# A change to a kernel

A Trainium2 kernel in raw Bass. Each change is traced through the code before it is run; then its result is given, and at the end why.

## The inputs

From the reference program:

~~~python
kernel_name = 'mk_flamingo_gated_d1_seqx_r4_f06d11'
~~~

The reference program's inputs, by name, type and shape:

~~~text
x: float32 [128, 128, 256]
ctx_768: float32 [128, 128, 192]
mask_BxS2_bf1: bool [128, 128]
g_xattn: float32 [1]
g_ffn: float32 [1]
L0_xattn_Wq: float32 [256, 256]
L0_xattn_Wk: float32 [192, 256]
L0_xattn_Wv: float32 [192, 256]
L0_xattn_Wo: float32 [256, 256]
L0_ffn_W1: float32 [1024, 256]
L0_ffn_b1: float32 [1024]
L0_ffn_W2: float32 [256, 1024]
L0_ffn_b2: float32 [256]
~~~

## The kernel

This version passes the check below. Parts that the changes do not touch are left out, as marked.

~~~python
from contextlib import ExitStack
import concourse.bass as bass
from concourse import mybir
F32 = mybir.dt.float32
F16 = mybir.dt.float16
BF16 = mybir.dt.bfloat16
I32 = mybir.dt.int32
U8 = mybir.dt.uint8
ACT = mybir.ActivationFunctionType
ALU = mybir.AluOpType
AX = mybir.AxisListType
HEADS = 16
# ... lines 13 to 16 left out
class Group:
    def __init__(self, half, parity):
        self.half, self.parity = half, parity
    def after(self, k):
        s = self.parity + k
        return Group(self.half + s // 2, s % 2)
# ... lines 23 to 25 left out
    def batch(self, b):
        return self.half * 4 + (2 * self.parity + b)
def bass_gated_cross_attention_ternary_ffn(
    nc: bass.Bass, x, ctx_in, mask, g_xattn, g_ffn, wq, wk, wv, wo, w1, b1, w2, b2, out
):
    B, S, D = x.shape
    C = ctx_in.shape[2]
    FF = w1.shape[0]
# ... lines 34 to 40 stand in the diff
    UNITS = HEADS // UH
    VC = 2 * HD + 1
    VH = HD + 1
    FB = FF // P
    QB = 4
    NQ = B // QB
    SCALE = float(HD) ** -0.5
    HR = 3 * HD
    SR = HR + 2
# ... lines 50 to 56 stand in the diff
    with ExitStack() as top:
        def sem(name):
            return top.enter_context(nc.semaphore(name))
        def sb(name, shape, dt, where=top):
            return where.enter_context(nc.sbuf_tensor(name, shape, dt))
        xres = sb("xres", [P, B, D], F32)
        ident = sb("ident", [P, P], F32)
        ident16 = sb("ident16", [P, P], F16)
        ones = sb("ones", [P, P], F32)
        gates = sb("gates", [P, 4], F32)
        stats = sb("stats", [P, QB, 6], F32)
        meanvar = sb("meanvar", [P, QB, 2], F32)
# ... lines 69 to 105 stand in the diff
        w2_raw = sb("w2_raw", [P, KD, FF], F32, two)
        w_neg = sb("w_neg", [P, FB * D], F16, two)
        w1_t = sb("w1_t", [P, FB, D], F16, two)
        w2_t = sb("w2_t", [P, KD, FF], F16, two)
        w1T = sb("w1T", [P, KD, FF], F16, two)
        w2T = sb("w2T", [P, FB, D], F16, two)
        b1_sb = sb("b1_sb", [P, FB], F32, two)
        b2_sb = sb("b2_sb", [P, D], F32, two)
        b2g = sb("b2g", [P, D], F32, two)
        yln = sb("yln", [P, QB, D], F32, two)
        y16 = [sb(f"y16_{p}", [P, 2, KD, QB * S], F16, two) for p in range(2)]
        hid = [sb(f"hid{p}", [P, QB * S], F32, two) for p in range(HBUF)]
        hidl = [sb(f"hidl{p}", [P, QB * S], F16, two) for p in range(HBUF)]
        ystage = [sb(f"ystage{p}", [P, QB, D], F32, two) for p in range(2)]
        two.close()
        bank = [top.enter_context(nc.psum_tensor(f"bank{i}", [P, 512], F32)) for i in range(8)]
        tr_bank, pj_bank = bank[0], bank[1]
# ... lines 123 to 126 left out
        weights_in = sem("weights_in")
        patterns_set = sem("patterns_set")
        mask_in = sem("mask_in")
        mask_f32 = sem("mask_f32")
        mask_transposed = sem("mask_transposed")
        mask_copied = sem("mask_copied")
        mask_counted = sem("mask_counted")
# ... lines 134 to 159 stand in the diff
        w_transposed, wT_copied = sem("w_transposed"), sem("wT_copied")
        b2_scaled = sem("b2_scaled")
        y_step, y_ready, y_done = sem("y_step"), sem("y_ready"), sem("y_done")
        y_transposed, y_high, y_split = sem("y_transposed"), sem("y_high"), sem("y_split")
        biased = sem("biased")
# ... lines 165 to 168 left out
        def move_parts(sp, g, b, parts, src, dst, moved):
            for i, part in enumerate(parts):
                sp.dma_start(dst[g.parity][i * HD:(i + 1) * HD, b], src[:, part, b]).then_inc(moved[b], 16)
        def move_heads(sp, g, b, split, free):
            if free is not None:
                sp.wait_ge(scored, free)
            sp.wait_ge(q_split, split)
            move_parts(sp, g, b, (0, 1, 0), q16[g.parity], q_rows, q_moved)
            sp.wait_ge(k_split, split)
            move_parts(sp, g, b, (0, 0, 1), k16, k_rows, k_moved)
# ... lines 179 to 183 left out
        def load_ctx(sp, g):
            sp.dma_start(ctx_sb[g.parity][:], ctx_v[:, bass.ds(g.batch(0), 2), :]).then_inc(
                ctx_loaded[g.parity], 16)
        def sp_group(sp, g, left):
            first = isinstance(g.half, int) and g.n == 0
            def held(value):
                return value if isinstance(value, int) else sp.snap(value)
            split1, split2 = held(g.n + 2), held(g.n + 3)
            scored_before = None if first else held(2 * UNITS * g.n)
            scored_b0 = held((g.n + 3) * (2 * UNITS) - 5 * UNITS)
            max_b1, max_b0 = held(g.batch(1) + 1), held(g.batch(0) + 3)
# ... lines 195 to 198 left out
            if left >= 3:
                sp.wait_ge(ctx_transposed, split1)
                load_ctx(sp, g.after(3))
            if left >= 1:
                move_heads(sp, g.after(1), 1, split1, scored_before)
            move_max(sp, g, 1, max_b1)
            if left >= 2:
                move_heads(sp, g.after(2), 0, split2, scored_b0)
            if left >= 1:
                move_max(sp, g.after(1), 0, max_b0)
        def transpose_x(pe, g, tr_free):
            for busy in tr_free:
                pe.wait_ge(*busy)
            pe.wait_ge(ln_done, 2 * (g.n + 1))
            for k in range(KD):
                for b in range(2):
# ... lines 215 to 252 stand in the diff
            n = g.batch(b) * UNITS + u
            if not (isinstance(n, int) and n < 2):
                pe.wait_ge(max_taken, n - 1)
            if u == 0:
                pe.wait_ge(k_moved[b], 16 * 3 * (g.n + 1))
                pe.wait_ge(q_moved[b], 16 * 3 * (g.n + 1))
            for c in range(UH):
                last = pe.matmul(sm_bank[u % 2][:, c * S:(c + 1) * S],
                                 q_rows[g.parity][0:HD, b, u * UH + c, :],
                                 k_rows[g.parity][0:HD, b, u * UH + c, :], start=True, stop=True)
            last.then_inc(rough_scored, 1)
        def transpose_max(pe, g, b, tr_free):
            for busy in tr_free:
                pe.wait_ge(*busy)
            n = g.batch(b)
            pe.wait_ge(max_split, n + 1)
            pe.transpose(tr_bank[0:2 * HEADS, 0:S // 2].bitcast(F16), smax16[:, b, :],
                         ident16[:]).then_inc(max_transposed, 1)
            return [(maxT_copied, n + 1)]
        def scores(pe, g, b, u):
            n = g.batch(b) * UNITS + u
            if u == 0:
                pe.wait_ge(max_moved[b], 16 * (g.n + 1))
            if not (isinstance(n, int) and n < 2):
                pe.wait_ge(exp_done, n - 1)
            for c in range(UH):
                last = pe.matmul(st_bank[u % 2][:, c * S:(c + 1) * S],
                                 k_rows[g.parity][0:SR, b, u * UH + c, :],
                                 q_rows[g.parity][0:SR, b, u * UH + c, :], start=True, stop=True)
            last.then_inc(scored, 1)
        def weigh(pe, g, b, u):
            n = g.batch(b)
# ... lines 285 to 288 left out
            if u == 0 and not (isinstance(n, int) and n < 2):
                pe.wait_ge(norm_done, n - 1)
            for c in range(UH):
                h = u * UH + c
                o = pv_bank[b][:, h * VH:(h + 1) * VH]
                high = prob[u][:].bitcast(BF16)[:, 2 * c * S + 1:2 * (c + 1) * S:2]
                low = probl[u][:, c * S:(c + 1) * S]
                vh, vl = v16[g.parity][:, b, h, 0:VH], v16[g.parity][:, b, h, VH:VC]
                pe.matmul(o, high, vh, start=(h == 0), stop=False, skip_group_check=True)
                pe.matmul(o[:, 0:HD], high, vl, start=False, stop=False, skip_group_check=True)
                pe.matmul(o, low, vh, start=False, stop=False, skip_group_check=True)
                last = pe.matmul(o[:, 0:HD], low, vl, start=False, stop=(h == HEADS - 1), skip_group_check=True)
            last.then_inc(weighed, 1)
        def transpose_attn(pe, n, b, tr_free):
            for busy in tr_free:
                pe.wait_ge(*busy)
            pe.wait_ge(norm_done, n + 1)
            for k in range(KD):
# ... lines 307 to 320 stand in the diff
            pe.wait_ge(consts_set, NC_SETS)
            pe.wait_ge(mask_f32, 1)
            pe.transpose(st_bank[0][:, 0:B], maskT, ident[:]).then_inc(mask_transposed, 1)
            pe.wait_ge(mask_copied, 1)
            pe.matmul(st_bank[1][:, 0:B], ones[:], vmask[:], start=True, stop=True).then_inc(mask_counted, 1)
# ... lines 326 to 333 stand in the diff
            pe.wait_ge(q_split, 1)
            for m in range(KD):
                project_k(pe, g0, m)
            tr = transpose_x(pe, g1, tr)
            pe.wait_ge(k_split, 1)
            for b in range(2):
                project_v(pe, g0, b)
            tr = transpose_ctx(pe, g1, tr)
            pe.wait_ge(v_split, 1)
            for m in range(KD):
                project_q(pe, g1, m)
            tr = transpose_x(pe, g0.after(2), tr)
            for u in range(2):
                rough_scores(pe, g0, 0, u)
            pe.wait_ge(q_split, 2)
            project_k(pe, g1, 0)
            for u in range(2, UNITS):
                rough_scores(pe, g0, 0, u)
            project_k(pe, g1, 1)
            transpose_max(pe, g0, 0, tr)
            for u in range(2):
                rough_scores(pe, g0, 1, u)
        def pe_group(pe, g, left):
            first = isinstance(g.half, int) and g.n == 0
            before, g1, g2 = g.after(-1), g.after(1), g.after(2)
            tr = [(maxT_copied, 1)] if first else []
# ... lines 360 to 384 left out
            if left >= 2:
                pe.wait_ge(q_split, g.n + 3)
# ... lines 387 to 394 left out
            if left >= 1:
                rough_scores(pe, g1, 0, 3)
            scores(pe, g, 1, 1)
            weigh(pe, g, 0, 3)
            if left >= 3:
                tr = transpose_x(pe, g.after(3), tr)
            if left >= 1:
                rough_scores(pe, g1, 1, 0)
            scores(pe, g, 1, 2)
            weigh(pe, g, 1, 0)
            if left >= 1:
                tr = transpose_max(pe, g1, 0, tr)
                if left >= 2:
                    pe.wait_ge(k_split, g.n + 3)
                else:
                    pe.wait_ge(v_split, g.n + 1)
                project_v(pe, g1, 0)
            if left >= 1:
                rough_scores(pe, g1, 1, 1)
            scores(pe, g, 1, 3)
            weigh(pe, g, 1, 1)
            tr = transpose_attn(pe, g.batch(0), 0, tr)
            if left >= 1:
                project_v(pe, g1, 1)
            if left == 0:
                tr = project_out(pe, g.batch(0), tr)
                for u in range(2, UNITS):
# ... lines 422 to 427 stand in the diff
                act.wait_ge(x_transposed, g.n)
            for b in range(2):
                r = 2 * g.parity + b
                act.activation(xln[:, b, :], row_of(g.batch(b)), ACT.Identity, bias=norm[:, 1, r:r + 1],
                               scale=norm[:, 0, r:r + 1]).then_inc(ln_done, 1)
        def copy_xT(act, g):
# ... lines 434 to 460 stand in the diff
                act.wait_ge(weighed, 2 * UNITS * (g.n - 1))
            act.wait_ge(masks_picked, g.n + 1)
            for b in range(2):
                last = act.activation(v16[g.parity][:, b, :, 0:HD],
                                      pj_bank[:, b * D:(b + 1) * D].rearrange("p (h d) -> p h d", h=HEADS),
                                      ACT.Identity, bias=0.0, scale=masks[g.parity][:, b:b + 1])
            last.then_inc(v_high, 1)
        def copy_maxT(act, g, b):
            n = g.batch(b)
            act.wait_ge(max_transposed, n + 1)
            if not (isinstance(g.half, int) and g.n == 0):
                act.wait_ge(max_moved[b], 16 * g.n)
            act.copy(smaxT[b][:],
                     tr_bank[0:2 * HEADS, 0:S // 2].bitcast(F16)).then_inc(maxT_copied, 1)
        def exponentials(act, g, b, u):
            n = g.batch(b) * UNITS + u
            act.wait_ge(scored, n + 1)
            if not (isinstance(n, int) and n < UNITS):
                act.wait_ge(weighed, n - (UNITS - 1))
            act.activation(prob[u][:], st_bank[u % 2][:], ACT.Exp, bias=0.0,
                           scale=masks[g.parity][:, 2 + b:3 + b]).then_inc(exp_done, 1)
        def copy_attnT(act, n):
# ... lines 483 to 495 stand in the diff
            high_k(act, g0)
            copy_xT(act, g1)
            high_v(act, g0)
            copy_ctxT(act, g1)
            apply_x(act, g0.after(2))
            high_q(act, g1)
            copy_xT(act, g0.after(2))
            copy_maxT(act, g0, 0)
            high_k(act, g1)
        def act_group(act, g, left):
            first = isinstance(g.half, int) and g.n == 0
            g1, g2, g3 = g.after(1), g.after(2), g.after(3)
            exponentials(act, g, 0, 0)
            exponentials(act, g, 0, 1)
            if left >= 2:
                copy_ctxT(act, g2)
                high_q(act, g2)
# ... lines 513 to 515 left out
            if not first:
                copy_attnT(act, g.batch(0) - 1)
            if left >= 3:
                apply_x(act, g3)
            if left >= 2:
                high_k(act, g2)
# ... lines 522 to 534 left out
        def ln_part(dve, i, rows, step, base, ready):
# ... lines 536 to 545 left out
            elif i == 2:
                dve.tensor_scalar(half, meanvar[:, :, 1], EPS, -0.5, ALU.add, ALU.mult)
                last = dve.tensor_scalar(t, meanvar[:, :, 1], EPS, None, ALU.add)
            elif i == 3:
                last = dve.tensor_scalar(y.bitcast(I32), t.bitcast(I32), -0.5, RSQRT_SEED, ALU.mult, ALU.add)
            elif i == LN_PARTS - 1:
                dve.scalar_tensor_tensor(norm[:, 1, :], meanvar[:, :, 0], -1.0, norm[:, 0, :], ALU.mult,
                                         ALU.mult).then_inc(ready, 1)
                return
            elif i % 3 == 1:
                last = dve.tensor_tensor(t, y, y, ALU.mult)
            elif i % 3 == 2:
                last = dve.tensor_tensor(t, t, half, ALU.mult)
            else:
                last = dve.scalar_tensor_tensor(norm[:, 0, :] if i == LN_PARTS - 2 else y, t, 1.5, y, ALU.add,
                                                ALU.mult)
            last.then_inc(step, 1)
        def row_of(batch):
            return xres[:, bass.ds(batch, 1), :].rearrange("p o d -> p (o d)")
        def norm_x(dve, half, parts):
            for i in parts:
                if i == 0:
                    dve.wait_ge(x_in, 16 * (half + 1))
                if i == LN_PARTS - 2 and not (isinstance(half, int) and half == 0):
# ... lines 570 to 586 stand in the diff
            for c, source in ((0, vmask), (2, escale)):
                last = pool.tensor_tensor(masks[g.parity][:, c:c + 2], source[:, bass.ds(g.batch(0), 2)],
                                          ones[:, 0:2], ALU.mult)
# ... lines 590 to 596 stand in the diff
            dve.wait_ge(v_high, g.n + 1)
            for b in range(2):
                last = dve.scalar_tensor_tensor(
                    v16[g.parity][:, b, :, VH:VC],
                    pj_bank[:, b * D:(b + 1) * D].rearrange("p (h d) -> p h d", h=HEADS),
                    masks[g.parity][:, b:b + 1], v16[g.parity][:, b, :, 0:HD], ALU.mult, ALU.subtract)
            last.then_inc(v_split, 1)
        def take_max(dve, g, b, u):
            n = g.batch(b) * UNITS + u
            dve.wait_ge(rough_scored, n + 1)
            dve.tensor_reduce(smax[:, b, u * UH:(u + 1) * UH],
                              sm_bank[u % 2][:].rearrange("p (h j) -> p h j", h=UH), AX.X,
                              ALU.max).then_inc(max_taken, 1)
        def round_max(dve, g, b):
            n = g.batch(b)
            dve.wait_ge(max_taken, (n + 1) * UNITS)
            dve.tensor_scalar(smax16[:, b, 0:HEADS], smax[:, b, :], 1.0 / MAX_UNIT, None,
                              ALU.mult).then_inc(max_rounded, 1)
        def low_max(dve, g, b):
            n = g.batch(b)
            dve.wait_ge(max_rounded, n + 1)
            dve.scalar_tensor_tensor(smax16[:, b, HEADS:2 * HEADS], smax[:, b, :], 1.0 / MAX_UNIT,
                                     smax16[:, b, 0:HEADS], ALU.mult, ALU.subtract).then_inc(max_split, 1)
        def pv_of(b):
            return pv_bank[b][:, 0:HEADS * VH].rearrange("p (h c) -> p h c", h=HEADS)
        def sum_weighed(dve, n, b):
            dve.wait_ge(weighed, (n + 1) * UNITS)
            if not (isinstance(n, int) and n < 2):
                dve.wait_ge(attn_transposed, n - 1)
            dve.reciprocal(rsum[:, b, :], pv_of(b)[:, :, HD]).then_inc(norm_read, 1)
        def normalise(dve, n, b):
            dve.wait_ge(norm_read, n + 1)
            dve.tensor_tensor(attn[b][:], pv_of(b)[:, :, 0:HD],
                              rsum[:, b, :].unsqueeze(2).to_broadcast([P, HEADS, HD]),
# ... lines 631 to 639 stand in the diff
            g0, g1 = Group(0, 0), Group(0, 1)
# ... lines 641 to 668 stand in the diff
            low_max(dve, g0, 0)
            low_k(dve, g1)
            for u in range(2):
                take_max(dve, g0, 1, u)
        def dve_group(dve, g, left):
            first = isinstance(g.half, int) and g.n == 0
            g1, g2 = g.after(1), g.after(2)
            def norm(i):
                if left == 0:
                    norm_y(dve, Group(0, 0), (i,))
# ... lines 679 to 684 stand in the diff
            norm(1)
            take_max(dve, g, 1, 3)
            round_max(dve, g, 1)
            norm(2)
            low_max(dve, g, 1)
            norm(3)
            if not first:
                sum_weighed(dve, g.batch(0) - 1, 1)
                norm(4)
                normalise(dve, g.batch(0) - 1, 1)
# ... lines 695 to 700 stand in the diff
                take_max(dve, g1, 0, 0)
            norm(6)
# ... lines 703 to 708 stand in the diff
            if left >= 2:
                low_k(dve, g2)
            norm(9)
            if not first:
                add_attention(dve, g.batch(0) - 1)
            norm(10)
            if left >= 1:
                take_max(dve, g1, 0, 3)
                round_max(dve, g1, 0)
                norm(11)
# ... lines 719 to 724 stand in the diff
            if left >= 1:
                take_max(dve, g1, 1, 0)
            norm(13)
            if left >= 1:
# ... lines 729 to 739 stand in the diff
            pool.wait_ge(exp_done, n + 1)
            pool.tensor_tensor(probl[u][:], prob[u][:], prob[u][:].bitcast(BF16)[:, 1::2],
                               ALU.subtract).then_inc(prob_split, 1)
        def pool_group(pool, g, left):
            for b in range(2):
                for u in range(UNITS):
                    low_prob(pool, g, b, u)
                    if b == 1 and u == 0 and left >= 1:
                        pick_masks(pool, g.after(1))
# ... lines 749 to 761 left out
        def sum_weights(dve, i):
            dve.wait_ge(ffn_in, 16 * 2)
            dve.tensor_reduce(wstat[:, i:i + 1], (w1_raw, w2_raw)[i][:].rearrange("p a b -> p (a b)"), AX.X,
                              ALU.add, apply_absolute_value=True).then_inc(w_step, 1)
        def thresholds(dve):
# ... lines 767 to 770 left out
            dve.tensor_scalar(wstat[:, 4:6], wstat[:, 2:4], -1.0, None, ALU.mult).then_inc(w_step, 1)
            dve.wait_ge(w_step, 4)
        def make_ternary(dve, i):
            raw, tern = ((w1_raw, w1_t), (w2_raw, w2_t))[i]
# ... lines 775 to 779 left out
            dve.scalar_tensor_tensor(tern[:].rearrange("p a b -> p (a b)"), flat, wstat[:, 2 + i:3 + i],
                                     w_neg[:], ALU.is_gt, ALU.subtract).then_inc(w_ternary, 1)
        def scale_b2(dve):
            dve.wait_ge(ffn_b2_in, 16)
            dve.tensor_scalar(b2g[:], b2_sb[:], gate_f, None, ALU.mult).then_inc(b2_scaled, 1)
        def prepare_weights_pe(pe):
            pe.wait_ge(w_step, 2)
            pe.matmul(h_bank[0][:, 0:2], ones[:], wstat[:, 0:2], start=True, stop=True).then_inc(w_summed, 1)
# ... lines 788 to 805 left out
        def prepare_weights_act(act):
            flat = [w1T[:, k, :] for k in range(KD)] + [
                w2T[:, 4 * q:4 * q + 4, :].rearrange("p f d -> p (f d)") for q in range(FB // 4)]
            for q, dst in enumerate(flat):
                act.wait_ge(w_transposed, q + 1)
                act.copy(dst, y_bank[0][q % 2][:].bitcast(F16)).then_inc(wT_copied, 1)
# ... lines 812 to 815 left out
        def norm_y(dve, g, parts):
            for i in parts:
                if i == LN_PARTS - 2:
                    if isinstance(g.half, int) and g.n == 0:
                        dve.wait_ge(ln_done, B)
                    else:
                        dve.wait_ge(y_done, QB * g.n)
                rows = [row_of(g.n * QB + b) for b in range(QB)] if i == 0 else ()
                ln_part(dve, i, rows, y_step, g.n * (LN_PARTS - 1), y_ready)
        def apply_y(act, g, batches):
            act.wait_ge(y_ready, g.n + 1)
            if not (isinstance(g.half, int) and g.n == 0):
                act.wait_ge(y_transposed, KD * g.n)
            for b in batches:
                act.activation(yln[:, b, :], row_of(g.n * QB + b), ACT.Identity, bias=norm[:, 1, b:b + 1],
                               scale=norm[:, 0, b:b + 1]).then_inc(y_done, 1)
        def transpose_y(pe, g):
            pe.wait_ge(y_done, QB * (g.n + 1))
            for k in range(KD):
                if not (isinstance(g.half, int) and g.n == 0):
                    pe.wait_ge(y_split, KD * g.n)
# ... lines 837 to 839 left out
        def high_y(act, g):
            for k in range(KD):
                act.wait_ge(y_transposed, KD * g.n + (k + 1))
                if k == 0 and not (isinstance(g.half, int) and g.n < 2):
                    act.wait_ge(h_made, FB * (g.n - 1))
                act.copy(y16[g.parity][:, 0, k, :], yt_bank[k][:]).then_inc(y_high, 1)
        def low_y(dve, g):
            for k in range(KD):
                dve.wait_ge(y_high, KD * g.n + (k + 1))
                dve.tensor_tensor(y16[g.parity][:, 1, k, :], yt_bank[k][:], y16[g.parity][:, 0, k, :],
                                  ALU.subtract).then_inc(y_split, 1)
        def hidden(pe, g, f):
            n = g.n * FB + f
            if f == 0:
                pe.wait_ge(y_split, KD * (g.n + 1))
# ... lines 855 to 863 left out
        def gelu(act, g, f):
            n = g.n * FB + f
            act.wait_ge(h_made, n + 1)
            if not (isinstance(n, int) and n < HBUF):
                act.wait_ge(h_used, n - (HBUF - 1))
            act.activation(hid[f % HBUF][:], h_bank[f % 2][:], ACT.Gelu, bias=b1_sb[:, f:f + 1]).then_inc(gelu_done, 1)
        def low_h(dve, g, f):
            n = g.n * FB + f
            dve.wait_ge(gelu_done, n + 1)
            dve.tensor_tensor(hidl[f % HBUF][:], hid[f % HBUF][:], hid[f % HBUF][:].bitcast(BF16)[:, 1::2],
                              ALU.subtract).then_inc(h_split, 1)
# ... lines 875 to 886 left out
        def pe_step(pe, g, left):
            first = isinstance(g.half, int) and g.n == 0
# ... lines 889 to 902 left out
        def act_step(act, g, left):
            first = isinstance(g.half, int) and g.n == 0
# ... lines 905 to 911 left out
        def add_y(dve, g, batches):
            dve.wait_ge(h_used, FB * (g.n + 1))
# ... lines 914 to 916 left out
            for b in batches:
                o = y_bank[g.parity][b // 2][:, (b % 2) * D:(b % 2 + 1) * D]
                dve.scalar_tensor_tensor(ystage[g.parity][:, b, :], o, gate_f,
                                         xres[:, bass.ds(g.n * QB + b, 1), :].rearrange("p o d -> p (o d)"),
                                         ALU.mult, ALU.add).then_inc(y_added, 1)
        def dve_step(dve, g, left):
            first = isinstance(g.half, int) and g.n == 0
            for f in range(FB):
                low_h(dve, g, f)
                if f < 4 and left >= 1:
                    norm_y(dve, g.after(1), (range(0, 2), range(2, 6), range(6, 10), range(10, LN_PARTS))[f])
                if f in (4, 5) and not first:
                    add_y(dve, g.after(-1), range((f - 4) * QB // 2, (f - 3) * QB // 2))
                if f == FB - 2 and left >= 1:
                    low_y(dve, g.after(1))
            if left == 0:
                add_y(dve, g, range(QB))
        def pool_step(pool, g, left):
            pool.wait_ge(y_done, QB * (g.n + 1))
            rows = xres[:, bass.ds(g.n * QB, QB), :]
            pool.tensor_tensor(rows, rows, b2g[:].unsqueeze(1).to_broadcast([P, QB, D]), ALU.add).then_inc(biased, 1)
        def sp_step(sp, g, left):
            sp.wait_ge(y_added, QB * (g.n + 1))
            sp.dma_start(out_v[:, bass.ds(g.n * QB, QB), :], ystage[g.parity][:]).then_inc(y_out[g.parity], 16)
        block = top.enter_context(nc.Block())
        @block.sync
        def _(sp):
            sp.dma_start(escale[:].bitcast(U8)[:, 0:S], mask).then_inc(mask_in, 16)
# ... lines 945 to 955 stand in the diff
            sp.wait_ge(ln_ready, 1)
            load_x(sp, 1)
            sp.wait_ge(ctx_transposed, 1)
            load_ctx(sp, Group(1, 0))
            sp.wait_ge(k_rows_set, 2)
# ... lines 961 to 971 left out
            sp.wait_ge(x1_done, B)
            with nc.allow_non_contiguous_dma(reason="1024 biases, one a row"):
# ... lines 974 to 979 left out
        def _(pool):
            pool.memset(ident[:], 0.0).then_inc(consts_set, 1)
# ... lines 982 to 985 left out
            pool.tensor_copy(ident16[:], ident[:]).then_inc(consts_set, 1)
# ... lines 987 to 1004 left out
        def _(act):
            act_first(act)
            over_groups(act, act_group, 2)
            act.wait_ge(x1_done, B)
# ... lines 1009 to 1013 left out
        def _(dve):
            dve_first(dve)
            over_groups(dve, dve_group, 2)
            dve.wait_ge(x1_done, B)
# ... lines 1018 to 1044 left out
~~~

## The check

Each version is built for the chip and then run in the instruction-level simulator with its race detector on. The run must end, and the outputs must be finite and agree with the reference within bounds. A version can fail by a data race, a semaphore race, a deadlock, NaN or inf, wrong values, a read of memory that it has not written, or a refusal by the build. The simulator fills memory that was never written with NaN and refuses most reads of bytes that still belong to an earlier tile.

## Change 1, to the kernel above

~~~diff
--- before.py
+++ after.py
@@ -34,7 +34,8 @@
     P = 128
     HD = D // HEADS
     KD = D // P
-    C1 = C - P
+    CK = C // 2
+    WS = 64.0
     T = 2 * S
     NG = B // 2
     UH = 4
@@ -50,7 +51,7 @@
     MAX_UNIT = 64.0
     LAG = 2
     HBUF = 4
-    assert S == P and D == KD * P and 0 < C1 <= P and UH * S == 512 and B % 8 == 0 and FB % HBUF == 0
+    assert S == P and D == KD * P and CK <= P and C == 2 * CK and UH * S == 512 and B % 8 == 0 and FB % HBUF == 0
     x_v = x.rearrange("b s d -> s b d")
     out_v = out.rearrange("b s d -> s b d")
     ctx_v = ctx_in.rearrange("b s c -> s b c")
@@ -69,37 +70,40 @@
         rstd = sb("rstd", [P, 3, QB], F32)
         norm = sb("norm", [P, 2, QB], F32)
         wstat = sb("wstat", [P, 8], F32)
-        gate_x, gate_f = gates[:, 2:3], gates[:, 3:4]
+        gate_xw, gate_f = gates[:, 0:1], gates[:, 3:4]
         one = ExitStack()
         q_rows, k_rows = [None] * 2, [None] * 2
         for p in range(2):
             q_rows[p] = sb(f"q_rows{p}", [SR, 2, HEADS, S], F16, one)
             k_rows[p] = sb(f"k_rows{p}", [64, 2, HEADS, S], F16, one)
-        wq_sb = sb("wq_sb", [P, KD, D], F32, one)
-        wk_sb = sb("wk_sb", [P, 2, D], F32, one)
-        wv_sb = sb("wv_sb", [P, 2, D], F32, one)
-        wo_sb = sb("wo_sb", [P, KD, D], F32, one)
+        wq16 = sb("wq16", [P, 2, KD, D], F16, one)
+        wk16 = sb("wk16", [CK, 2, 2, D], F16, one)
+        wv16 = sb("wv16", [CK, 2, 2, D], F16, one)
+        wo16 = sb("wo16", [P, 2, KD, D], F16, one)
+        vone = sb("vone", [P, HEADS], F32, one)
         vmask = sb("vmask", [P, B], F32, one)
         escale = sb("escale", [P, B], F32, one)
         masks = [sb(f"masks{p}", [P, 4], F32, one) for p in range(2)]
         ctx_sb = [sb(f"ctx_sb{p}", [P, 2, C], F32, one) for p in range(2)]
         xln = sb("xln", [P, 2, D], F32, one)
-        xlnT = sb("xlnT", [P, KD, T], F32, one)
-        ctxT = [sb(f"ctxT{p}", [P, 2, T], F32, one) for p in range(2)]
+        xT16 = sb("xT16", [P, 2, KD, T], F16, one)
+        ctxT16 = [sb(f"ctxT16_{p}", [CK, 2, 2, T], F16, one) for p in range(2)]
         q16 = [sb(f"q16_{p}", [P, 2, 2, KD, S], F16, one) for p in range(2)]
         k16 = sb("k16", [P, 2, 2, KD, S], F16, one)
         v16 = [sb(f"v16_{p}", [P, 2, HEADS, VC], F16, one) for p in range(2)]
         prob = [sb(f"prob{p}", [P, UH * S], F32, one) for p in range(UNITS)]
         probl = [sb(f"probl{p}", [P, UH * S], F16, one) for p in range(UNITS)]
         wq_raw = prob[0][:].rearrange("p (k n) -> p k n", k=KD)
-        wk_raw = prob[1][:].rearrange("p (k n) -> p k n", k=2)
+        wk_raw = prob[1][0:CK].rearrange("p (k n) -> p k n", k=2)
+        wv_raw = prob[2][0:CK].rearrange("p (k n) -> p k n", k=2)
+        wo_raw = prob[3][:].rearrange("p (k n) -> p k n", k=KD)
         smax = sb("smax", [P, 2, HEADS], F32, one)
         smax16 = sb("smax16", [P, 2, 2 * HEADS], F16, one)
         smaxT = [sb(f"smaxT{p}", [2 * HEADS, S], F16, one) for p in range(2)]
         rsum = sb("rsum", [P, 2, HEADS], F32, one)
         attn = [sb(f"attn{p}", [P, HEADS, HD], F32, one) for p in range(2)]
-        attnT = sb("attnT", [P, KD, S], F32, one)
-        maskT = attnT[:, 0, :]
+        attnT16 = sb("attnT16", [P, 2, KD, S], F16, one)
+        maskT = xln[:, 1, 0:P]
         one.close()
         two = ExitStack()
         w1_raw = sb("w1_raw", [P, FB, D], F32, two)
@@ -134,26 +138,26 @@
         mask_set = sem("mask_set")
         masks_picked, v_masked = sem("masks_picked"), sem("v_masked")
         gates_in = sem("gates_in")
-        gates_set = sem("gates_set")
+        gates_set, gate_scaled = sem("gates_set"), sem("gate_scaled")
         x_in = sem("x_in")
         ctx_loaded = [sem(f"ctx_loaded{p}") for p in range(2)]
         ln_step = sem("ln_step")
         ln_ready, ln_done = sem("ln_ready"), sem("ln_done")
-        x_transposed, xT_copied = sem("x_transposed"), sem("xT_copied")
-        ctx_transposed, ctxT_copied = sem("ctx_transposed"), sem("ctxT_copied")
+        x_transposed, xT_high, xT_split = sem("x_transposed"), sem("xT_high"), sem("xT_split")
+        ctx_transposed, ctxT_high, ctxT_split = sem("ctx_transposed"), sem("ctxT_high"), sem("ctxT_split")
         q_made, q_high, q_split = sem("q_made"), sem("q_high"), sem("q_split")
         k_made, k_high, k_split = sem("k_made"), sem("k_high"), sem("k_split")
         v_made, v_high, v_split = sem("v_made"), sem("v_high"), sem("v_split")
         q_moved = [sem(f"q_moved{b}") for b in range(2)]
         k_moved = [sem(f"k_moved{b}") for b in range(2)]
-        weights_permuted = sem("weights_permuted")
+        weights_high, weights_split = sem("weights_high"), sem("weights_split")
         rough_scored, max_taken = sem("rough_scored"), sem("max_taken")
         max_rounded, max_split = sem("max_rounded"), sem("max_split")
         max_transposed, maxT_copied = sem("max_transposed"), sem("maxT_copied")
         max_moved = [sem(f"max_moved{b}") for b in range(2)]
         scored, exp_done, prob_split = sem("scored"), sem("exp_done"), sem("prob_split")
         weighed, norm_read, norm_done = sem("weighed"), sem("norm_read"), sem("norm_done")
-        attn_transposed, attnT_copied = sem("attn_transposed"), sem("attnT_copied")
+        attn_transposed, attnT_high, attnT_split = sem("attn_transposed"), sem("attnT_high"), sem("attnT_split")
         projected, x1_done = sem("projected"), sem("x1_done")
         ffn_in, b1_in, ffn_b2_in = sem("ffn_in"), sem("b1_in"), sem("ffn_b2_in")
         w_step, w_summed, w_ternary = sem("w_step"), sem("w_summed"), sem("w_ternary")
@@ -215,38 +219,48 @@
                     last = pe.transpose(tr_bank[:, k * T + b * S:k * T + (b + 1) * S],
                                         xln[:, b, k * P:(k + 1) * P], ident[:])
             last.then_inc(x_transposed, 1)
-            return [(xT_copied, g.n + 1)]
+            return [(xT_split, g.n + 1)]
         def transpose_ctx(pe, g, tr_free):
             for busy in tr_free:
                 pe.wait_ge(*busy)
             pe.wait_ge(ctx_loaded[g.parity], 16 * (g.half + 1))
-            for b in range(2):
-                pe.transpose(tr_bank[:, b * S:(b + 1) * S], ctx_sb[g.parity][:, b, 0:P], ident[:])
-            for b in range(2):
-                last = pe.transpose(tr_bank[0:C1, T + b * S:T + (b + 1) * S],
-                                    ctx_sb[g.parity][:, b, P:C], ident[:])
+            for k in range(2):
+                for b in range(2):
+                    last = pe.transpose(tr_bank[0:CK, k * T + b * S:k * T + (b + 1) * S],
+                                        ctx_sb[g.parity][:, b, k * CK:(k + 1) * CK], ident[:])
             last.then_inc(ctx_transposed, 1)
-            return [(ctxT_copied, g.n + 1)]
+            return [(ctxT_split, g.n + 1)]
+        SPLIT = ((0, 0), (0, 1), (1, 0))
+        def by_batch(m):
+            return pj_bank[:].rearrange("p (b m s) -> p m b s", m=KD, b=2)[:, m]
         def project_q(pe, g, m):
             if m == 0:
-                pe.wait_ge(xT_copied, g.n + 1)
+                pe.wait_ge(xT_split, g.n + 1)
             for k in range(KD):
-                last = pe.matmul(pj_bank[:, m * T:(m + 1) * T], wq_sb[:, k, m * P:(m + 1) * P],
-                                 xlnT[:, k, :], start=(k == 0), stop=(k == KD - 1))
+                for i, (wp, xp) in enumerate(SPLIT):
+                    last = pe.matmul(by_batch(m), wq16[:, wp, k, m * P:(m + 1) * P],
+                                     xT16[:, xp, k, :].rearrange("p (b s) -> p b s", b=2),
+                                     start=(k == 0 and i == 0 and m == 0), stop=(k == KD - 1 and i == 2),
+                                     skip_group_check=True)
             if m == KD - 1:
                 last.then_inc(q_made, 1)
         def project_k(pe, g, m):
             if m == 0:
-                pe.wait_ge(ctxT_copied, g.n + 1)
-            for k, rows in enumerate((P, C1)):
-                last = pe.matmul(pj_bank[:, m * T:(m + 1) * T], wk_sb[0:rows, k, m * P:(m + 1) * P],
-                                 ctxT[g.parity][0:rows, k, :], start=(k == 0), stop=(k == 1))
+                pe.wait_ge(ctxT_split, g.n + 1)
+            for k in range(2):
+                for i, (wp, xp) in enumerate(SPLIT):
+                    last = pe.matmul(by_batch(m), wk16[:, wp, k, m * P:(m + 1) * P],
+                                     ctxT16[g.parity][:, xp, k, :].rearrange("p (b s) -> p b s", b=2),
+                                     start=(k == 0 and i == 0 and m == 0), stop=(k == 1 and i == 2),
+                                     skip_group_check=True)
             if m == KD - 1:
                 last.then_inc(k_made, 1)
         def project_v(pe, g, b):
-            for k, rows in enumerate((P, C1)):
-                last = pe.matmul(pj_bank[:, b * D:(b + 1) * D], ctxT[g.parity][0:rows, k, b * S:(b + 1) * S],
-                                 wv_sb[0:rows, k, :], start=(k == 0), stop=(k == 1))
+            for k in range(2):
+                for i, (wp, xp) in enumerate(SPLIT):
+                    last = pe.matmul(pj_bank[:, b * D:(b + 1) * D], ctxT16[g.parity][:, xp, k, b * S:(b + 1) * S],
+                                     wv16[:, wp, k, :], start=(k == 0 and i == 0 and b == 0),
+                                     stop=(k == 1 and i == 2), skip_group_check=True)
             if b == 1:
                 last.then_inc(v_made, 1)
         def rough_scores(pe, g, b, u):
@@ -307,14 +321,15 @@
                 last = pe.transpose(tr_bank[:, k * S:(k + 1) * S],
                                     attn[b][:].rearrange("p h d -> p (h d)")[:, k * P:(k + 1) * P], ident[:])
             last.then_inc(attn_transposed, 1)
-            return [(attnT_copied, n + 1)]
+            return [(attnT_split, n + 1)]
         def project_out(pe, n, tr_free):
             for busy in tr_free:
                 pe.wait_ge(*busy)
-            pe.wait_ge(attnT_copied, n + 1)
+            pe.wait_ge(attnT_split, n + 1)
             for k in range(KD):
-                last = pe.matmul(tr_bank[:, 0:D], attnT[:, k, :], wo_sb[:, k, :], start=(k == 0),
-                                 stop=(k == KD - 1))
+                for i, (wp, xp) in enumerate(SPLIT):
+                    last = pe.matmul(tr_bank[:, 0:D], attnT16[:, xp, k, :], wo16[:, wp, k, :],
+                                     start=(k == 0 and i == 0), stop=(k == KD - 1 and i == 2))
             last.then_inc(projected, 1)
             return [(x1_done, n + 1)]
         def pe_first(pe):
@@ -326,8 +341,7 @@
             g0, g1 = Group(0, 0), Group(0, 1)
             pe.wait_ge(ln_done, 2)
             tr = transpose_x(pe, g0, [])
-            pe.wait_ge(weights_in, 16 * 6)
-            pe.wait_ge(weights_permuted, 4)
+            pe.wait_ge(weights_split, 4)
             for m in range(KD):
                 project_q(pe, g0, m)
             tr = transpose_ctx(pe, g0, tr)
@@ -422,6 +436,10 @@
                     weigh(pe, g, 1, u)
                 tr = transpose_attn(pe, g.batch(1), 1, tr)
                 project_out(pe, g.batch(1), tr)
+        def permuted(w, m):
+            return w[:, m * P:(m + 1) * P].rearrange("p (d j) -> p d j", d=HD)
+        def permuted_raw(raw, m):
+            return raw.rearrange("p (j m d) -> p m d j", m=KD, d=HD)[:, m]
         def apply_x(act, g):
             act.wait_ge(ln_ready, g.half + 1)
             if not (isinstance(g.half, int) and g.n == 0):
@@ -434,27 +452,26 @@
             act.wait_ge(x_transposed, g.n + 1)
             if not (isinstance(g.half, int) and g.n == 0):
                 act.wait_ge(q_made, g.n)
-            act.copy(xlnT[:].rearrange("p k t -> p (k t)"), tr_bank[:]).then_inc(xT_copied, 1)
+            act.copy(xT16[:, 0].rearrange("p k t -> p (k t)"), tr_bank[:]).then_inc(xT_high, 1)
         def copy_ctxT(act, g):
             act.wait_ge(ctx_transposed, g.n + 1)
             if not (isinstance(g.half, int) and g.n < 2):
                 act.wait_ge(v_made, g.n - 1)
-            act.copy(ctxT[g.parity][:, 0, :], tr_bank[:, 0:T])
-            act.copy(ctxT[g.parity][0:C1, 1, :], tr_bank[0:C1, T:2 * T]).then_inc(ctxT_copied, 1)
-        def by_batch(psum):
-            return psum[:].rearrange("p (m b s) -> p b m s", m=KD, b=2)
+            act.copy(ctxT16[g.parity][:, 0].rearrange("p k t -> p (k t)"), tr_bank[0:CK, :]).then_inc(ctxT_high, 1)
         def high_q(act, g):
             act.wait_ge(q_made, g.n + 1)
             if not (isinstance(g.half, int) and g.n < 2):
                 for b in range(2):
                     act.wait_ge(q_moved[b], 16 * 3 * (g.n - 1))
-            act.copy(q16[g.parity][:, 0], by_batch(pj_bank)).then_inc(q_high, 1)
+            act.activation(q16[g.parity][:, 0].rearrange("p b m s -> p (b m s)"), pj_bank[:], ACT.Identity, bias=0.0,
+                           scale=1.0 / WS).then_inc(q_high, 1)
         def high_k(act, g):
             act.wait_ge(k_made, g.n + 1)
             if not (isinstance(g.half, int) and g.n == 0):
                 for b in range(2):
                     act.wait_ge(k_moved[b], 16 * 3 * g.n)
-            act.copy(k16[:, 0], by_batch(pj_bank)).then_inc(k_high, 1)
+            act.activation(k16[:, 0].rearrange("p b m s -> p (b m s)"), pj_bank[:], ACT.Identity, bias=0.0,
+                           scale=1.0 / WS).then_inc(k_high, 1)
         def high_v(act, g):
             act.wait_ge(v_made, g.n + 1)
             if not (isinstance(g.half, int) and g.n < 2):
@@ -483,13 +500,25 @@
             act.wait_ge(attn_transposed, n + 1)
             if not (isinstance(n, int) and n == 0):
                 act.wait_ge(projected, n)
-            act.copy(attnT[:].rearrange("p k t -> p (k t)"), tr_bank[:, 0:KD * S]).then_inc(attnT_copied, 1)
+            act.copy(attnT16[:, 0].rearrange("p k t -> p (k t)"), tr_bank[:, 0:KD * S]).then_inc(attnT_high, 1)
+        def high_weights(act):
+            act.wait_ge(weights_in, 16 * 4)
+            for i, (raw, w) in enumerate(((wq_raw, wq16), (wk_raw, wk16), (wv_raw, wv16), (wo_raw, wo16))):
+                for k in range(2):
+                    if i >= 2:
+                        last = act.activation(w[:, 0, k, :], raw[:, k, :], ACT.Identity, bias=0.0, scale=WS)
+                        continue
+                    for m in range(KD):
+                        last = act.activation(permuted(w[:, 0, k], m), permuted_raw(raw[:, k], m), ACT.Identity,
+                                              bias=0.0, scale=WS)
+                last.then_inc(weights_high, 1)
         def act_first(act):
             g0, g1 = Group(0, 0), Group(0, 1)
             apply_x(act, g0)
             act.wait_ge(gates_in, 32)
             act.activation(gates[:, 2:4], gates[:, 0:2], ACT.Tanh).then_inc(gates_set, 1)
             copy_xT(act, g0)
+            high_weights(act)
             high_q(act, g0)
             copy_ctxT(act, g0)
             apply_x(act, g1)
@@ -570,17 +599,41 @@
                     dve.wait_ge(ln_done, QB * half)
                 rows = [row_of(half * QB + b) for b in range(QB)] if i == 0 else ()
                 ln_part(dve, i, rows, ln_step, half * (LN_PARTS - 1), ln_ready)
+        def low_x(dve, g):
+            dve.wait_ge(xT_high, g.n + 1)
+            dve.tensor_tensor(xT16[:, 1].rearrange("p k t -> p (k t)"), tr_bank[:],
+                              xT16[:, 0].rearrange("p k t -> p (k t)"), ALU.subtract).then_inc(xT_split, 1)
+        def low_ctx(dve, g):
+            dve.wait_ge(ctxT_high, g.n + 1)
+            dve.tensor_tensor(ctxT16[g.parity][:, 1].rearrange("p k t -> p (k t)"), tr_bank[0:CK, :],
+                              ctxT16[g.parity][:, 0].rearrange("p k t -> p (k t)"),
+                              ALU.subtract).then_inc(ctxT_split, 1)
+        def low_attn(dve, n):
+            dve.wait_ge(attnT_high, n + 1)
+            dve.tensor_tensor(attnT16[:, 1].rearrange("p k t -> p (k t)"), tr_bank[:, 0:KD * S],
+                              attnT16[:, 0].rearrange("p k t -> p (k t)"), ALU.subtract).then_inc(attnT_split, 1)
         def low_q(dve, g):
             dve.wait_ge(q_high, g.n + 1)
-            for b in range(2):
-                last = dve.tensor_tensor(q16[g.parity][:, 1, b], by_batch(pj_bank)[:, b], q16[g.parity][:, 0, b],
-                                         ALU.subtract)
-            last.then_inc(q_split, 1)
+            dve.scalar_tensor_tensor(q16[g.parity][:, 1].rearrange("p b m s -> p (b m s)"), pj_bank[:], 1.0 / WS,
+                                     q16[g.parity][:, 0].rearrange("p b m s -> p (b m s)"), ALU.mult,
+                                     ALU.subtract).then_inc(q_split, 1)
         def low_k(dve, g):
             dve.wait_ge(k_high, g.n + 1)
-            for b in range(2):
-                last = dve.tensor_tensor(k16[:, 1, b], by_batch(pj_bank)[:, b], k16[:, 0, b], ALU.subtract)
-            last.then_inc(k_split, 1)
+            dve.scalar_tensor_tensor(k16[:, 1].rearrange("p b m s -> p (b m s)"), pj_bank[:], 1.0 / WS,
+                                     k16[:, 0].rearrange("p b m s -> p (b m s)"), ALU.mult,
+                                     ALU.subtract).then_inc(k_split, 1)
+        def low_weights(dve):
+            for i, (raw, w) in enumerate(((wq_raw, wq16), (wk_raw, wk16), (wv_raw, wv16), (wo_raw, wo16))):
+                dve.wait_ge(weights_high, i + 1)
+                for k in range(2):
+                    if i >= 2:
+                        last = dve.scalar_tensor_tensor(w[:, 1, k, :], raw[:, k, :], WS, w[:, 0, k, :], ALU.mult,
+                                                        ALU.subtract)
+                        continue
+                    for m in range(KD):
+                        last = dve.scalar_tensor_tensor(permuted(w[:, 1, k], m), permuted_raw(raw[:, k], m), WS,
+                                                        permuted(w[:, 0, k], m), ALU.mult, ALU.subtract)
+                last.then_inc(weights_split, 1)
         def pick_masks(pool, g):
             if not (isinstance(g.half, int) and g.n < 2):
                 pool.wait_ge(weighed, 2 * UNITS * (g.n - 1))
@@ -590,7 +643,7 @@
             last.then_inc(masks_picked, 1)
             pool.wait_ge(masks_picked, g.n + 1)
             for b in range(2):
-                last = pool.tensor_tensor(v16[g.parity][:, b, :, HD], ones[:, 0:HEADS],
+                last = pool.tensor_tensor(v16[g.parity][:, b, :, HD], vone[:],
                                           masks[g.parity][:, b:b + 1].to_broadcast([P, HEADS]), ALU.mult)
             last.then_inc(v_masked, 1)
         def low_v(dve, g):
@@ -631,9 +684,12 @@
                               ALU.mult).then_inc(norm_done, 1)
         def add_attention(dve, n):
             dve.wait_ge(projected, n + 1)
+            if isinstance(n, int) and n == 0:
+                dve.wait_ge(gate_scaled, 1)
             row = xres[:, bass.ds(n, 1), :].rearrange("p o d -> p (o d)")
-            dve.scalar_tensor_tensor(row, tr_bank[:, 0:D], gate_x, row, ALU.mult, ALU.add).then_inc(x1_done, 1)
+            dve.scalar_tensor_tensor(row, tr_bank[:, 0:D], gate_xw, row, ALU.mult, ALU.add).then_inc(x1_done, 1)
         def dve_first(dve):
+            dve.memset(vone[:], WS)
             dve.memset(ones[:], 1.0).then_inc(consts_set, 1)
             dve.wait_ge(mask_in, 16)
             dve.tensor_copy(maskT, escale[:].bitcast(U8)[:, 0:B]).then_inc(mask_f32, 1)
@@ -641,28 +697,26 @@
             norm_x(dve, 0, range(LN_PARTS))
             dve.wait_ge(mask_transposed, 1)
             dve.tensor_copy(vmask[:], st_bank[0][:, 0:B]).then_inc(mask_copied, 1)
-            dve.wait_ge(weights_in, 16 * 6)
-            for raw, w in ((wq_raw, wq_sb), (wk_raw, wk_sb)):
-                for k in range(2):
-                    rows = C1 if raw is wk_raw and k == 1 else P
-                    for m in range(KD):
-                        last = dve.tensor_copy(
-                            w[0:rows, k, m * P:(m + 1) * P].rearrange("p (d j) -> p d j", d=HD),
-                            raw[0:rows, k, :].rearrange("p (j m d) -> p m d j", m=KD, d=HD)[:, m])
-                    last.then_inc(weights_permuted, 1)
             dve.wait_ge(mask_counted, 1)
             dve.tensor_scalar(maskT, st_bank[1][:, 0:B], 0.5, None, ALU.is_lt)
             dve.tensor_scalar(escale[:], st_bank[1][:, 0:B], 0.5, SCALE, ALU.is_gt, ALU.mult).then_inc(mask_f32, 1)
             dve.wait_ge(mask_f32, 2)
             dve.tensor_tensor(vmask[:], vmask[:], maskT, ALU.max).then_inc(mask_set, 1)
             dve.wait_ge(mask_set, 1)
+            low_x(dve, g0)
+            low_weights(dve)
             low_q(dve, g0)
             dve.wait_ge(gates_set, 1)
+            dve.tensor_scalar(gates[:, 0:1], gates[:, 2:3], 1.0 / WS, None, ALU.mult).then_inc(gate_scaled, 1)
+            low_ctx(dve, g0)
             low_k(dve, g0)
+            low_x(dve, g1)
             norm_x(dve, 1, range(0, LN_PARTS - 2))
             low_v(dve, g0)
             norm_x(dve, 1, range(LN_PARTS - 2, LN_PARTS))
+            low_ctx(dve, g1)
             low_q(dve, g1)
+            low_x(dve, g0.after(2))
             for u in range(UNITS):
                 take_max(dve, g0, 0, u)
             round_max(dve, g0, 0)
@@ -679,6 +733,8 @@
                 if g.parity == 0 and left >= 4:
                     norm_x(dve, g.half + 2, (i,))
             norm(0)
+            if not first:
+                low_attn(dve, g.batch(0) - 2)
             take_max(dve, g, 1, 2)
             if not first:
                 add_attention(dve, g.batch(0) - 2)
@@ -695,6 +751,7 @@
             else:
                 norm(4)
             if left >= 2:
+                low_ctx(dve, g2)
                 low_q(dve, g2)
             norm(5)
             if left >= 1:
@@ -703,6 +760,8 @@
             if left >= 1:
                 take_max(dve, g1, 0, 1)
             norm(7)
+            if not first:
+                low_attn(dve, g.batch(0) - 1)
             if left >= 1:
                 take_max(dve, g1, 0, 2)
             norm(8)
@@ -719,6 +778,8 @@
                 low_max(dve, g1, 0)
             else:
                 norm(11)
+            if left >= 3:
+                low_x(dve, g.after(3))
             sum_weighed(dve, g.batch(0), 0)
             norm(12)
             normalise(dve, g.batch(0), 0)
@@ -729,11 +790,13 @@
                 take_max(dve, g1, 1, 1)
                 low_v(dve, g1)
             if left == 0:
+                low_attn(dve, g.batch(0))
                 sum_weights(dve, 0)
                 add_attention(dve, g.batch(0))
                 sum_weighed(dve, g.batch(1), 1)
                 sum_weights(dve, 1)
                 normalise(dve, g.batch(1), 1)
+                low_attn(dve, g.batch(1))
                 add_attention(dve, g.batch(1))
         def low_prob(pool, g, b, u):
             n = g.batch(b) * UNITS + u
@@ -945,11 +1008,9 @@
             load_x(sp, 0)
             load_ctx(sp, Group(0, 0))
             sp.dma_start(wq_raw, wq.rearrange("(k p) n -> p k n", p=P)).then_inc(weights_in, 16)
-            sp.dma_start(wk_raw[:, 0, :], wk[0:P, :]).then_inc(weights_in, 16)
-            sp.dma_start(wk_raw[0:C1, 1, :], wk[P:C, :]).then_inc(weights_in, 16)
-            sp.dma_start(wv_sb[:, 0, :], wv[0:P, :]).then_inc(weights_in, 16)
-            sp.dma_start(wv_sb[0:C1, 1, :], wv[P:C, :]).then_inc(weights_in, 16)
-            sp.dma_start(wo_sb[:], wo.rearrange("(k p) n -> p k n", p=P)).then_inc(weights_in, 16)
+            sp.dma_start(wk_raw, wk.rearrange("(k p) n -> p k n", p=CK)).then_inc(weights_in, 16)
+            sp.dma_start(wv_raw, wv.rearrange("(k p) n -> p k n", p=CK)).then_inc(weights_in, 16)
+            sp.dma_start(wo_raw, wo.rearrange("(k p) n -> p k n", p=P)).then_inc(weights_in, 16)
             load_ctx(sp, Group(0, 1))
             sp.dma_start(gates[:, 0:1], g_xattn.partition_broadcast(P)).then_inc(gates_in, 16)
             sp.dma_start(gates[:, 1:2], g_ffn.partition_broadcast(P)).then_inc(gates_in, 16)
~~~

### Trace

1. The diff, in order.
   - Constants: `CK = C // 2`, `WS = 64.0`, and a changed assertion.
   - Buffers: fp16 high/low pairs `wq16`, `wk16`, `wv16`, `wo16`, `xT16`, `ctxT16`, `attnT16`; new `vone`; raw weights over `prob[0..3]`; `maskT` moves from `attnT[:, 0, :]` to `xln[:, 1, 0:P]`; gate column 0 is reused as `gate_xw`.
   - Semaphores: `gate_scaled`, and `_high`/`_split` pairs for x, ctx, attn and weights.
   - PE: transposes return the split semaphores; projections use three fp16 products, with one `start` per `pj_bank` use.
   - ACT: high copies, scaled copies of q and k, `high_weights`.
   - DVE: low parts, `low_weights`, gate scaling, removal of the permutation block and its `weights_in` wait; `low_*` calls placed in the groups.
   - Pool: `vone[:]` replaces `ones`.
   - SP: four weight DMAs in place of six.

2. Does a single `start` per bank lose a partial sum? `project_q` uses `by_batch(m)`: m=0 covers columns 0:128 and 256:384; m=1 covers 128:256 and 384:512. `start` is true only at m=0, k=0, i=0. The Trainium skill's PSUM page says that this clears the bits of the whole bank over the written quadrants, and that a later matmul without it overwrites where the bit is clear. The m=1 columns are therefore overwritten by their first product, then accumulated. `project_v` at b=1 (columns 256:512) behaves the same. Sound.

3. Do the raw weights survive in `prob`? Four DMAs raise `weights_in` to 64, and `high_weights` waits 16 * 4. DVE reads the raw data after `weights_high` reaches 1 to 4 and raises `weights_split` to 4. PE waits 4 before any projection, so `exponentials`, which waits `scored`, writes `prob[u]` much later. Closed by `pe.wait_ge(weights_split, 4)`.

4. Can startup form a cycle? PE does `transpose_x(g0)`; ACT `copy_xT` raises `xT_high` to 1; DVE `low_x` raises `xT_split` to 1. ACT goes to `high_weights`, DVE to `low_weights`. PE projects q, ACT `high_q`, DVE `low_q`. PE `transpose_ctx(g0)` needs `xT_split` 1, already met; ACT and DVE split ctx. ACT `apply_x(g1)` needs only `ln_ready` 1. DVE reaches `low_x(g1)` after `low_k(g0)`, and ACT has `high_k` before `copy_xT(g1)`. DVE `norm_x(1)` comes before ACT's `apply_x(g0.after(2))` needs it. No cycle shows in this prefix.

5. The gate: DVE writes `gates[:, 0:1]` after waiting `gates_set` 1, which ACT's Tanh raises after reading `gates[:, 0:2]`. `add_attention` for batch 0 waits `gate_scaled` 1, and later batches follow on the same engine. That overwrite is ordered.

6. `vone`: DVE writes WS into all HEADS columns immediately before the `ones` memset that increments `consts_set`. VectorE is a strict FIFO. The first lines of Pool's schedule are left out, so its exact wait cannot be quoted; nothing printed shows a fault here.

7. Who else touches the new bytes of `maskT`? It is now columns 0:128 of `xln[:, 1, :]`. ACT's `apply_x` writes `xln[:, b, :]` for b = 0 and 1, so at b=1 it covers `maskT` entirely. PE's `transpose_x(g0)` reads `xln[:, 1, 0:128]` at k=0. In the old text `maskT` sat in `attnT`, first written by `copy_attnT`, much later.

8. DVE order in `dve_first`: `tensor_copy(maskT, ...)` raises `mask_f32` to 1; then `norm_x(dve, 0, range(LN_PARTS))` raises `ln_ready` to 1; then it waits `mask_transposed` 1, copies `vmask`, waits `mask_counted` 1, and writes `tensor_scalar(maskT, st_bank[1][:, 0:B], 0.5, None, ALU.is_lt)`. `maskT` is read again by the `ALU.max` into `vmask` after `mask_f32` 2.

9. ACT order: the first work of `act_first` is `apply_x(act, g0)`. It waits `ln_ready` g.half + 1 = 1. For g0 the guard `not (isinstance(g.half, int) and g.n == 0)` is false, so `x_transposed` is not awaited. ACT then writes `xln[:, 0, :]` and `xln[:, 1, :]`, raising `ln_done` to 2. Nothing in this path involves `mask_transposed`, `mask_counted`, `mask_f32` or `mask_set`.

10. Could a wait order ACT's write against DVE's second `maskT` write? `ln_ready` 1 is raised before that write, so it orders only the first `tensor_copy`. DVE's second write waits `mask_counted`, which PE raises after the mask matmul; PE waits `ln_done` 2 only afterwards. DVE therefore has no edge from `ln_done`, and ACT none from the second write. Two engines write the same 512 bytes per partition unordered.

11. Does the PE side add a barrier? PE's mask transpose reads `maskT` after `mask_f32` 1, but ACT awaits no `mask_transposed`, so that read is also unordered against ACT's b=1 write. Afterwards PE waits `ln_done` 2 and transposes `xln[:, 1, 0:128]`, while DVE may still write 0/1 flags there or read them for the `max`. `mask_set` is raised after those DVE operations, yet neither `transpose_x(g0, [])` nor `copy_xT` awaits it. `low_x` comes after them on DVE, but only its split is ordered, not PE's read.

12. Could a left-out line order the pair? `apply_x` and the start of `act_first` stand fully in the diff. The DVE stretch from the first mask copy through the second write is printed apart from one line (640), whose content the printed `g0, g1 = Group(0, 0), Group(0, 1)` supplies. No barrier fits there.

13. Weighing: the startup alias is present on every schedule, because no edge joins ACT's `xln[:, 1, :]` writes to DVE's late `maskT` write. Depending on timing it would also corrupt batch 1 of the first group or the valid mask, but the race detector meets the unordered accesses first, near the start of the run. The PSUM flags, weight aliases, gate reuse and startup order hold. The forecast is a data race on `xln` through `maskT`.

Verdict before the run: it fails with a data race (chance of passing: 4 in 100).

### Result

The version failed with a data race.

~~~text
RaceCondition: Single-core race (core 0)
WRITE(xln) without proper synchronization with prior op READ(xln) which is PE instruction #1, but this WRITE is only synchronized with PE instructions through #0.
Prior Instruction I-698 :  PE Matmult wait:S[mask_f32]>=1 out=[dt.float32@bank4_set:[[512, 128], [1, 128]]] in=[dt.float32@ident_set:[[128, 128], [1, 128]], dt.float32@xln_set+256:[[512, 128], [1, 128]]] start_tensor_calc=True stop_tensor_calc=True is_transpose=True tile_size=(128, 128) tile_position=(0, 0)  update:S[mask_transposed]++1
Current Instruction I-4160 : ACT Activation out=[dt.float32@xln_set+256:[[512, 128], [1, 256]]] in=[dt.float32@xres_set+256:[[32768, 128], [1, 256]], dt.float32@norm_set+5:[[8, 128], [1, 1]], dt.float32@norm_set+1:[[8, 128], [1, 1]], 0] func=ActivationFunctionType.Identity  update:S[ln_done]++1
~~~

## Trying a fix

Steps 7 to 11 found this fault. PE instruction #1 is step 11's mask transpose on `mask_f32`; I-4160 is step 9's second `apply_x` write, at `xln_set+256`. `maskT` needs startup-idle bytes; `attn[0]` provides them, first written by `normalise`, on DVE itself.

~~~diff
--- before.py
+++ after.py
@@ -104,5 +104,5 @@
         attn = [sb(f"attn{p}", [P, HEADS, HD], F32, one) for p in range(2)]
         attnT16 = sb("attnT16", [P, 2, KD, S], F16, one)
-        maskT = xln[:, 1, 0:P]
+        maskT = attn[0][:].rearrange("p h d -> p (h d)")[:, 0:P]
         one.close()
         two = ExitStack()
~~~

DVE waits `mask_transposed` and finishes both mask passes before its first `normalise` can write `attn[0]`, and PE reads it only after `norm_done`, so both conflicts with `apply_x` disappear. The alias is fp32, 128 columns wide and takes no extra SBUF. The remaining risk is a second fault hidden behind this early stop: the new `low_*` order in the groups, where some PE and ACT lines are left out, or the numerical bounds. Passing is likelier than not. Chance of passing: 80 in 100.

The patched version passed the check.

The run confirms that moving `maskT` to `attn[0]` cures the fault under the check; the patched version was not run on a chip. The single hunk gives up only the placement in `xln` and adds no wait. The forecast's "PE reads it only after `norm_done`" is false of these bytes: PE's mask transpose reads them earlier, after `mask_f32` 1. It holds for `transpose_attn`. That no left-out line uses `attn[0]` earlier is borne out only by this pass.

## Why change 1 failed

The rule comes from the message: a write must be synchronized with another engine's prior read of the same bytes. Before the change `attnT` protected `maskT`, since `copy_attnT` writes it only after `attn_transposed`, which PE raises behind its mask work and, through its wait for `norm_done`, behind DVE's mask passes.

On a chip the results could be wrong (not run): the Trainium skill's overview calls unsynchronized access to one memory a real hazard. By the code's order, DVE flags can replace normalised x of batch 1, or ACT can overwrite flags before the `max`.

The trace in hindsight. The forecast was right. Step 9 decided it, with steps 10 and 11: ACT's path has no mask wait, and step 11 names the PE read that the message reports. Steps 10 and 13 put the DVE write first, while the detector reported the PE read.

Step 4 is false where it says "`apply_x(g1)` needs only `ln_ready` 1". For g1, g.n is 1, so it also waits `x_transposed` 1; `transpose_x(g0)` raises it, and no cycle follows.

Step 12 is false in saying that `apply_x` stands fully in the diff. Only its first lines do; the rest, from `act.wait_ge(x_transposed, g.n)` on, stands in the kernel listing. It also passes over `ln_part`, which that DVE stretch calls and whose lines 536 to 545 are left out. Its conclusion that no barrier fits there holds: the message shows the PE read unordered, and a wait for `ln_done` inside `ln_part` would stand before the `ln_ready` that `apply_x` needs.

Step 6 rested on left-out Pool lines. It is false that the first lines are all left out: the `ident` memset and the `ident16` copy are printed, but no wait is. The patched version keeps `vone`, the PSUM flags, the `prob` aliases and the gate reuse, which settles those doubts for the simulator only.

To carry over. When scratch is moved into an alias of a working buffer, list that buffer's first ordinary writer and check that it is ordered after every scratch read and write, on each engine, its own included, by the waits or explicit drains up to it. A wait that a first-trip guard skips does not count.
